# A change to a kernel

A Trainium2 kernel in raw Bass. Each change is traced through the code before it is run; then its result is given, and at the end why.

## The inputs

From the reference program:

~~~python
kernel_name = 'mk_xattn_ffn_d1_seqx_r8_6baa46'
~~~

The reference program's inputs, by name, type and shape:

~~~text
x: float32 [8, 256, 128]
ctx_1024: float32 [8, 256, 128]
L0_xattn_Wq: float32 [128, 128]
L0_xattn_bq: float32 [128]
L0_xattn_Wk: float32 [128, 128]
L0_xattn_bk: float32 [128]
L0_xattn_Wv: float32 [128, 128]
L0_xattn_bv: float32 [128]
L0_xattn_Wo: float32 [128, 128]
L0_xattn_bo: float32 [128]
L0_ffn_Wr: float32 [128, 8]
L0_ffn_br: float32 [8]
L0_ffn_W1: float32 [8, 128, 256]
L0_ffn_b1: float32 [8, 256]
L0_ffn_W2: float32 [8, 256, 128]
L0_ffn_b2: float32 [8, 128]
~~~

## The kernel

This version passes the check below. Parts that the changes do not touch are left out, as marked.

~~~python
import concourse.bass as bass
from concourse import mybir
from contextlib import ExitStack
F32 = mybir.dt.float32
F32R = mybir.dt.float32r
U32 = mybir.dt.uint32
ALU = mybir.AluOpType
ACT = mybir.ActivationFunctionType
AX = mybir.AxisListType
B, S, D = 8, 256, 128
H, DK = 16, 8
E, DF = 8, 256
P = 128
NT = S // P
TILES = E * DF // P
HG = 8
SHIFT_ROW = 4 * DK
EPS = 1e-5
# ... lines 19 to 35 stand in the diff
        self.t, self.c = t, c
        self.n = 2 * t + c
        self.par = c % 2
    def back(self, lag):
# ... lines 40 to 45 stand in the diff
def wait_alone(eng, semaphore, value):
    if not isinstance(value, int):
        value = eng.to_reg(value)
        eng.wait_ge(semaphore, 1)
    eng.wait_ge(semaphore, value)
def steps(eng, one_step):
    first, last = LAG_D, B
# ... lines 53 to 59 left out
def xattn_moe(nc, x, ctx_in, Wq, bq, Wk, bk, Wv, bv, Wo, bo, Wr, br, W1, b1, W2, b2, out):
    es = ExitStack()
    with es:
        def sb(name, shape, dt=F32):
            return es.enter_context(nc.sbuf_tensor(name, shape, dt))
        def ps(name, shape):
            return es.enter_context(nc.psum_tensor(name, shape, F32))
        def sem(name):
            return es.enter_context(nc.semaphore(name))
# ... lines 69 to 72 left out
        inT = sb("inT", [P, 2, 2, S])
# ... lines 74 to 77 left out
        Qs = [sb(f"Qs{n}", [P, H, S], F32R) for n in range(2)]
# ... lines 79 to 87 stand in the diff
        ctxn = sb("ctxn", [P, NT, H, DK])
        ctxT = sb("ctxT", [P, S])
# ... lines 90 to 94 left out
        x2T = sb("x2T", [P, S])
        x2T_hi = sb("x2T_hi", [P, 2, S], F32R)
        x2T_lo = sb("x2T_lo", [P, 2, S], F32R)
        logits = sb("logits", [P, NT, E])
        top = sb("top", [P, NT, 8])
        top_i = sb("top_i", [P, NT, 8], U32)
        top_f = sb("top_f", [P, NT, 8])
        shifted = sb("shifted", [P, NT, E])
        pexp = sb("pexp", [P, NT, E])
        psum_e = sb("psum_e", [P, NT])
        rsum_e = sb("rsum_e", [P, NT])
        pick1 = sb("pick1", [P, NT, E])
        pick2 = sb("pick2", [P, NT, E])
        picked = sb("picked", [P, NT, E])
        cw = sb("cw", [P, NT, E])
# ... lines 110 to 115 stand in the diff
        eps = sb("eps", [P, NT])
        half = sb("half", [P, NT])
        expert_no = sb("expert_no", [P, E])
        wq = sb("wq", [P, D])
        wk = sb("wk", [P, D])
        wv = sb("wv", [P, D])
        wo = sb("wo", [P, D])
# ... lines 123 to 135 stand in the diff
        b2_in = sb("b2_in", [E, D])
        bias2 = sb("bias2", [E, D])
        s_bank = [ps(f"s_bank{n}", [P, NT, S]) for n in range(2)]
        m_bank = ps("m_bank", [P, NT, S])
        o_bank = ps("o_bank", [P, 2, S])
        z_bank = [ps(f"z_bank{n}", [P, 512]) for n in range(2)]
        y_bank = ps("y_bank", [P, 512])
        misc = ps("misc", [P, 512])
        cw_dram = nc.dram_tensor("cw_scratch", (2, E, S), F32, kind="Internal").ap()
        x0_loaded = sem("x0_loaded")
# ... lines 146 to 159 stand in the diff
        v_zero = sem("v_zero")
# ... lines 161 to 164 left out
        setup_bias2 = sem("setup_bias2")
# ... lines 166 to 171 left out
        xbo_ready = sem("xbo_ready")
# ... lines 173 to 178 left out
        v_ready = sem("v_ready")
        stacked = [sem("stacked0"), sem("stacked1")]
# ... lines 181 to 188 stand in the diff
        p_used = sem("p_used")
# ... lines 190 to 192 left out
        ctxn_ready = sem("ctxn_ready")
# ... lines 194 to 202 left out
        logits_ready = sem("logits_ready")
        route_step = sem("route_step")
# ... lines 205 to 209 left out
        cw_stored = sem("cw_stored")
# ... lines 211 to 288 stand in the diff
                                 x_all[:, bass.ds(NT * dd.n, NT), :]).then_inc(stored, 16)
            steps(sp, one_step)
            sp.wait_ge(stored, 16 * B)
        @block.gpsimd
        def _(pool):
            pool.memset(ident[:, :], 0.0).then_inc(ident_step, 1)
# ... lines 295 to 307 stand in the diff
                    .then_inc(vareps_ready[ln], 1)
                pool.wait_ge(vareps_ready[ln], b.n + 1)
# ... lines 310 to 316 stand in the diff
                    else:
                        pool.wait_ge(c_loaded, 16)
                    if not isinstance(a.n, int) or a.n >= 2:
                        pool.wait_ge(inT_ps, a.n - 1)
# ... lines 321 to 351 stand in the diff
                        act.wait_ge(s_ready, n + 1)
                        if s % 4 == 0 and (not isinstance(bb.n, int) or bb.n > 0 or s >= P_BUFS):
# ... lines 354 to 361 stand in the diff
                    if s == MISC["inT"] and a.live():
                        act.wait_ge(inT_ps, a.n + 1)
                        act.activation(inT[:, a.par, :, :], misc[:, :].rearrange("p (w t) -> p w t", w=2),
                                       ACT.Copy).then_inc(inT_ready, 1)
                    if s == MISC["qk"] and a.live():
# ... lines 367 to 371 left out
                    if s == MISC["x2T"] and cc.live():
                        act.wait_ge(x2T_ps, cc.n + 1)
                        act.activation(x2T[:, :], misc[:, 0:S], ACT.Copy).then_inc(x2T_copy, 1)
                        act.activation(x2T_hi[:, cc.par, :], misc[:, 0:S], ACT.Copy).then_inc(x2T_copy, 1)
                    if s == MISC["router"] + 1 and cc.live():
# ... lines 377 to 389 stand in the diff
            steps(act, one_step)
# ... lines 391 to 400 stand in the diff
                    last = dve.bn_stats(stats[:, ln, t, :], src(t))
# ... lines 402 to 405 left out
            def normalise(b, ln, src, dst, done):
                dve.wait_ge(rstd_ready[ln], b.n + 1)
# ... lines 408 to 417 stand in the diff
                return x_all[:, bass.ds(NT * b.n, NT), :]
            def route(b):
                links = [0]
                def link(ins):
                    links[0] += 1
                    ins.then_inc(route_step, 1)
# ... lines 424 to 430 stand in the diff
                dve.tensor_tensor(shifted[:, :, :], logits[:, :, :], top[:, :, 0:1].broadcast_to([P, NT, E]),
                                  ALU.subtract).then_inc(shifted_ready, 1)
                dve.max_index(top_i[:, 0, :], top[:, 0, :], logits[:, 0, :])
                link(dve.max_index(top_i[:, 1, :], top[:, 1, :], logits[:, 1, :]))
                link(dve.tensor_copy(top_f[:, :, :], top_i[:, :, :]))
                dve.wait_ge(pexp_ready, b.n + 1)
                link(dve.tensor_reduce(psum_e[:, :], pexp[:, :, :], AX.X, ALU.add))
                link(dve.reciprocal(rsum_e[:, :], psum_e[:, :]))
                for t in range(NT):
                    for pick, k in ((pick1, 0), (pick2, 1)):
                        ins = dve.scalar_tensor_tensor(pick[:, t, :], expert_no[:, :], top_f[:, t, k:k + 1],
                                                       pexp[:, t, :], op0=ALU.is_equal, op1=ALU.mult)
                        if k == 1:
                            link(ins)
                link(dve.tensor_tensor(picked[:, :, :], pick1[:, :, :], pick2[:, :, :], ALU.add))
                dve.tensor_tensor(cw[:, :, :], picked[:, :, :],
                                  rsum_e[:, :].rearrange("p (t o) -> p t o", o=1).broadcast_to([P, NT, E]),
                                  ALU.mult).then_inc(cw_ready, 1)
                assert links[0] == ROUTE_CHAIN
            def one_step(i):
# ... lines 451 to 460 stand in the diff
                            dve.wait_ge(cw_b_ready, 16 * dd.n + 16)
# ... lines 462 to 475 stand in the diff
                        dve.reciprocal(rden[:, :, :], heads[:, :, :, DK]).then_inc(rden_ready, 1)
                        dve.wait_ge(rden_ready, cc.n + 1)
                        dve.tensor_tensor(ctxn[:, :, :, :], heads[:, :, :, 0:DK],
                                          rden[:, :, :].rearrange("p t (h o) -> p t h o", o=1)
# ... lines 480 to 485 stand in the diff
                        dve.tensor_tensor(x_batch(cc), misc[:, 0:S].rearrange("p (t d) -> p t d", t=NT),
                                          x_batch(cc), ALU.add).then_inc(x2_ready, 1)
# ... lines 488 to 491 left out
                    if s == MISC["qk"] and a.live():
                        dve.wait_ge(qk_hi_ready, 2 * a.n + 2)
                        for n, (w_c, hi, lo) in enumerate(((bq_c, q_hi, q_lo), (bk_c, k_hi, k_lo))):
                            dve.scalar_tensor_tensor(lo[:, a.par, :], misc[:, n * S:(n + 1) * S], w_c[:, :],
                                                     hi[:, a.par, :].bitcast(F32), op0=ALU.add,
                                                     op1=ALU.subtract).then_inc(qk_lo_ready, 1)
                    if s == MISC["x2T"] and cc.live():
                        dve.wait_ge(x2T_copy, 2 * cc.n + 2)
                        dve.tensor_tensor(x2T_lo[:, cc.par, :], misc[:, 0:S], x2T_hi[:, cc.par, :].bitcast(F32),
                                          ALU.subtract).then_inc(x2T_ready, 1)
                    if s == MISC["router"] and cc.live():
                        route(cc)
                    if s == MISC["v"] and m.live():
                        dve.wait_ge(v_ps, m.n + 1)
                        if static and m.n == 0:
                            dve.wait_ge(v_cols_ready, 1)
# ... lines 508 to 520 stand in the diff
                                      x_batch(dd), ALU.add).then_inc(out_ready, 1)
                if static and i.n == 0:
                    key_rows(1)
                    dve.memset(v_pad[:, :, :, :, :], 0.0).then_inc(v_zero, 1)
                    dve.wait_ge(v_zero, 1)
                    ones = v_pad[:, :, :, :, :].rearrange("p b t (k j) e -> p (b t k) j e", j=2)
                    for j in range(2):
# ... lines 528 to 549 stand in the diff
                if last_use[0]:
                    name, b = last_use[0]
                    pe.wait_ge(*(taken[name](b) if name in taken else b))
            def transpose(dst, src):
                return pe.transpose(dst, src, ident[0:src.shape[0], 0:src.shape[0]])
            def misc_use(name, b):
                bank_taken()
# ... lines 557 to 565 stand in the diff
                    for t in range(NT):
                        for g in range(2):
                            c = (t * 2 + g) * P
                            last = transpose(misc[:, c:c + P], oT[:, g, t * P:(t + 1) * P])
                    last.then_inc(heads_ps, 1)
                elif name == "ctxT":
                    pe.wait_ge(ctxn_ready, b.n + 1)
# ... lines 573 to 575 left out
                elif name == "wo":
                    pe.wait_ge(ctxT_ready, b.n + 1)
                    pe.wait_ge(wtail_loaded, 16 * LOADS_TAIL)
# ... lines 579 to 582 left out
                elif name == "inT":
                    pe.wait_ge(xn_ready, NT * b.n + NT)
                    pe.wait_ge(c_cur_ready, b.n + 1)
                    for w, src in enumerate((xn, c_cur)):
                        for t in range(NT):
                            c = w * S + t * P
                            last = transpose(misc[:, c:c + P], src[:, b.par, t, :])
# ... lines 590 to 601 stand in the diff
                    last.then_inc(v_ps, 1)
                elif name == "x2T":
                    pe.wait_ge(x2n_ready, NT * b.n + NT)
                    for t in range(NT):
                        last = transpose(misc[:, t * P:(t + 1) * P], x2n[:, t, :])
                    last.then_inc(x2T_ps, 1)
                elif name == "router":
                    pe.wait_ge(x2T_copy, 2 * b.n + 1)
                    for t in range(NT):
                        last = pe.matmul(misc[:, t * E:(t + 1) * E], x2T[:, t * P:(t + 1) * P], wr[:, :],
                                         start=True, stop=True)
                    last.then_inc(router_ps, 1)
                elif name == "cwT":
                    pe.wait_ge(cw_ready, b.n + 1)
# ... lines 616 to 658 stand in the diff
                            last = pe.matmul(s_bank[s % 2][:, k, :], Ks[bb.par][:, h, k * P:(k + 1) * P],
# ... lines 660 to 680 stand in the diff
                        b = i.back(MISC_LAG[name])
                        if slot == s and b.live():
                            misc_use(name, b)
# ... lines 684 to 703 stand in the diff
# ... lines 704 to 738 left out
~~~

## The check

Each version is built for the chip and then run in the instruction-level simulator with its race detector on. The run must end, and the outputs must be finite and agree with the reference within bounds. A version can fail by a data race, a semaphore race, a deadlock, NaN or inf, wrong values, a read of memory that it has not written, or a refusal by the build. The simulator fills memory that was never written with NaN and refuses most reads of bytes that still belong to an earlier tile. The race detector takes semaphore waits and drains, with what follows from them, as order. Queue order serves between TensorE's matmuls and transposes, except in the row-tile case below; on another engine it does not order a compute instruction's write after an earlier compute instruction's read, whatever the distance. It also counts as data races, when nothing orders them, two engines on one PSUM bank and 32-partition quadrant, reads included; two matmuls from different row tiles of one tiling mode into one bank and quadrant; and two Pool instructions in which different Q7 cores both read or both write the same 16 partitions, the cores being counted from each operand's start partition. A wait on an engine's compute instruction covers its earlier compute instructions. Most reads of SBUF or PSUM bytes last written under another tensor's name are refused, padding included.

## Change 1, to the kernel above

~~~diff
--- before.py
+++ after.py
@@ -19,17 +19,18 @@
 EXP_SCALE = float(DK) ** -0.5
 P_BUFS = 8
 G_BUFS = 4
-W2_LAG = 2
+W2_LAG = 3
 SLOTS = 16
 LAG_A, LAG_M, LAG_B, LAG_C, LAG_D = 0, 1, 2, 3, 4
 STEPS = B + LAG_D
-MISC = {"shift1": 0, "heads": 1, "ctxT": 2, "wo": 3, "inT": 4, "qk": 5, "x2T": 6, "router": 7,
+MISC = {"heads": 1, "ctxT": 2, "wo": 3, "inT": 4, "qk": 5, "x2T": 6, "router": 7,
         "v": 8, "shift0": 9, "cwT": 10}
-MISC_LAG = {"shift1": LAG_B, "heads": LAG_C, "ctxT": LAG_C, "wo": LAG_C, "inT": LAG_A, "qk": LAG_A,
+MISC_LAG = {"shift1": LAG_M, "heads": LAG_C, "ctxT": LAG_C, "wo": LAG_C, "inT": LAG_A, "qk": LAG_A,
             "x2T": LAG_C, "router": LAG_C, "v": LAG_M, "shift0": LAG_M, "cwT": LAG_C}
+BIAS2_SLOT = 8
 SETUP_STEP = 1
-LOADS_QKV, LOADS_W2, LOADS_TAIL = 5 + NT, 3, 2 + 2 * NT
-STACK_DMAS, SHIFT_DMAS = 9, 2
+LOADS_QK, LOADS_V, LOADS_W2, LOADS_TAIL = 4, 2, 3, 4
+PARTS_DMAS = 8
 ROUTE_CHAIN = 8
 class Batch:
     def __init__(self, t, c):
@@ -40,6 +41,10 @@
         return Batch(self.t, self.c - lag)
     def live(self):
         return not isinstance(self.n, int) or 0 <= self.n < B
+def stack_dmas(n):
+    return PARTS_DMAS * n + (max(n - 2, 0) if isinstance(n, int) else n - 2)
+def m_turn(n):
+    return 3 if isinstance(n, int) and n + LAG_M < LAG_D else 1
 def head_of(n):
     g, j, c = n // HG, n // 4 % 2, n % 4
     return g * HG + c * 2 + j
@@ -79,9 +84,9 @@
         Ks = [sb(f"Ks{n}", [P, H, S], F32R) for n in range(2)]
         v_pad = sb("v_pad", [P, 2, NT, H, 32])
         negm = sb("negm", [P, 2, NT, H])
-        sh_hi = sb("sh_hi", [HG, 2, S], F32R)
-        sh_lo = sb("sh_lo", [HG, 2, S], F32R)
-        zero_rows = sb("zero_rows", [2, HG * S])
+        negm_parts = sb("negm_parts", [P, 2, NT, 2, HG], F32R)
+        shift_rows = sb("shift_rows", [2 * HG, 2, S], F32R)
+        zero_rows = sb("zero_rows", [2 * HG, S])
         probs = sb("probs", [P, P_BUFS, NT, S])
         oT = sb("oT", [P, 2, S])
         rden = sb("rden", [P, NT, H])
@@ -110,6 +115,8 @@
         cwT = sb("cwT", [E, 2, S])
         cw_b = sb("cw_b", [P, 2, E, S])
         g_t = sb("g_t", [P, G_BUFS, S])
+        g_hi = sb("g_hi", [P, G_BUFS, S], F32R)
+        g_lo = sb("g_lo", [P, G_BUFS, S], F32R)
         yT = sb("yT", [P, S])
         ident = sb("ident", [P, P])
         empty_turn = sb("empty_turn", [P, 1])
@@ -123,13 +130,15 @@
         wr = sb("wr", [P, E])
         bq_c = sb("bq_c", [P, 1])
         bk_c = sb("bk_c", [P, 1])
-        bv_b = sb("bv_b", [P, NT, D])
-        bo_b = sb("bo_b", [P, NT, D])
-        br_b = sb("br_b", [P, NT, E])
-        w1_in = sb("w1_in", [P, TILES, P])
+        bv_b = sb("bv_b", [P, 1, D])
+        bo_b = sb("bo_b", [P, 1, D])
+        br_b = sb("br_b", [P, 1, E])
         w1_hi = sb("w1_hi", [P, TILES, P], F32R)
         w1_lo = sb("w1_lo", [P, TILES, P], F32R)
-        w2 = sb("w2", [P, TILES, P])
+        w2_hi = sb("w2_hi", [P, TILES, P], F32R)
+        w2_lo = sb("w2_lo", [P, TILES, P], F32R)
+        w1_in, w2_in = (cw_b[:, n, :, :].rearrange("p e s -> p (e s)").rearrange("p (n d) -> p n d", d=P)
+                        for n in range(2))
         b1_in = sb("b1_in", [P, TILES])
         b1_neg = sb("b1_neg", [P, TILES])
         b1_cols = sb("b1_cols", [P, TILES, E])
@@ -146,14 +155,15 @@
         x_loaded = sem("x_loaded")
         c0_loaded = sem("c0_loaded")
         c_loaded = sem("c_loaded")
-        wqkv_loaded = sem("wqkv_loaded")
+        wqk_loaded = sem("wqk_loaded")
+        wv_loaded = sem("wv_loaded")
         wtail_loaded = sem("wtail_loaded")
         w1_loaded = sem("w1_loaded")
         w2_loaded = sem("w2_loaded")
         const_ready = sem("const_ready")
         ident_step = sem("ident_step")
-        w1_hi_ready = sem("w1_hi_ready")
-        w1_ready = sem("w1_ready")
+        w_hi_ready = sem("w_hi_ready")
+        w_lo_ready = sem("w_lo_ready")
         q_rows_ready = sem("q_rows_ready")
         k_zero = sem("k_zero")
         k_rows_ready = sem("k_rows_ready")
@@ -181,8 +191,9 @@
         m_ready = sem("m_ready")
         negm_ready = sem("negm_ready")
         shift_ps = [sem("shift0_ps"), sem("shift1_ps")]
-        shift_hi = [sem("shift0_hi"), sem("shift1_hi")]
-        shift_lo = [sem("shift0_lo"), sem("shift1_lo")]
+        parts_hi = [sem("parts0_hi"), sem("parts1_hi")]
+        parts_ready = [sem("parts0_ready"), sem("parts1_ready")]
+        shift_ready = [sem("shift0_ready"), sem("shift1_ready")]
         shifts_in = [sem("shift0_in"), sem("shift1_in")]
         s_ready = sem("s_ready")
         p_ready = sem("p_ready")
@@ -211,78 +222,88 @@
         cw_b_ready = sem("cw_b_ready")
         z_ready = sem("z_ready")
         g_ready = sem("g_ready")
+        g_hi_ready = sem("g_hi_ready")
+        g_lo_ready = sem("g_lo_ready")
         y_ready = sem("y_ready")
         y_taken = sem("y_taken")
         out_ps = sem("out_ps")
         out_ready = sem("out_ready")
         stored = sem("stored")
         block = es.enter_context(nc.Block())
+        def m_scores(b, h):
+            if m_turn(b.n) == 1:
+                return m_bank[:, :, :]
+            n = (H * b.n + h) % m_turn(b.n)
+            return m_bank[:, :, :] if n == 0 else z_bank[n - 1][:, :].rearrange("p (t s) -> p t s", t=NT)
         @block.sync
         def _(sp):
             sp.dma_start(x_all[:, 0:NT, :], x[:, 0:NT, :]).then_inc(x0_loaded, 16)
             sp.dma_start(c_all[:, 0:NT, :], ctx_in[:, 0:NT, :]).then_inc(c0_loaded, 16)
-            sp.dma_start(wq[:, :], Wq).then_inc(wqkv_loaded, 16)
-            sp.dma_start(wk[:, :], Wk).then_inc(wqkv_loaded, 16)
-            sp.dma_start(wv[:, :], Wv).then_inc(wqkv_loaded, 16)
-            sp.dma_start(bq_c[:, :], bq).then_inc(wqkv_loaded, 16)
-            sp.dma_start(bk_c[:, :], bk).then_inc(wqkv_loaded, 16)
-            for t in range(NT):
-                sp.dma_start(bv_b[:, t, :], bv.broadcast_to([P, D])).then_inc(wqkv_loaded, 16)
+            sp.dma_start(wq[:, :], Wq).then_inc(wqk_loaded, 16)
+            sp.dma_start(wk[:, :], Wk).then_inc(wqk_loaded, 16)
+            sp.dma_start(bq_c[:, :], bq).then_inc(wqk_loaded, 16)
+            sp.dma_start(bk_c[:, :], bk).then_inc(wqk_loaded, 16)
             sp.dma_start(x_all[:, NT:, :], x[:, NT:, :]).then_inc(x_loaded, 16)
             sp.dma_start(c_all[:, NT:, :], ctx_in[:, NT:, :]).then_inc(c_loaded, 16)
-            for t in range(NT):
-                sp.dma_start(bo_b[:, t, :], bo.broadcast_to([P, D])).then_inc(wtail_loaded, 16)
-                sp.dma_start(br_b[:, t, :], br.broadcast_to([P, E])).then_inc(wtail_loaded, 16)
-            sp.dma_start(wo[:, :], Wo).then_inc(wtail_loaded, 16)
-            sp.dma_start(wr[:, :], Wr).then_inc(wtail_loaded, 16)
-            sp.dma_start(w1_in[:, :, :], W1).then_inc(w1_loaded, 16)
-            sp.dma_start(w2[:, :, :], W2).then_inc(w2_loaded, 16)
-            sp.dma_start(b1_in[:, :], b1).then_inc(w2_loaded, 16)
-            sp.dma_start(b2_in[:, :], b2).then_inc(w2_loaded, 16)
+            def later_loads():
+                sp.dma_start(wv[:, :], Wv).then_inc(wv_loaded, 16)
+                sp.dma_start(bv_b[:, 0, :], bv.broadcast_to([P, D])).then_inc(wv_loaded, 16)
+                sp.dma_start(bo_b[:, 0, :], bo.broadcast_to([P, D])).then_inc(wtail_loaded, 16)
+                sp.dma_start(br_b[:, 0, :], br.broadcast_to([P, E])).then_inc(wtail_loaded, 16)
+                sp.dma_start(wo[:, :], Wo).then_inc(wtail_loaded, 16)
+                sp.dma_start(wr[:, :], Wr).then_inc(wtail_loaded, 16)
+                sp.dma_start(w1_in, W1).then_inc(w1_loaded, 16)
+                sp.dma_start(w2_in, W2).then_inc(w2_loaded, 16)
+                sp.dma_start(b1_in[:, :], b1).then_inc(w2_loaded, 16)
+                sp.dma_start(b2_in[:, :], b2).then_inc(w2_loaded, 16)
             def stack(b, g):
                 heads = slice(HG * g, HG * (g + 1))
                 rows = slice(64 * g, 64 * g + 64)
                 sp.wait_ge(qk_lo_ready, 2 * b.n + 2)
                 if isinstance(b.n, int) and b.n < 2:
-                    sp.wait_ge(q_rows_ready, b.n + 1)
-                    sp.wait_ge(k_rows_ready, b.n + 1)
+                    sp.wait_ge(q_rows_ready, 2 * b.n + g + 1)
+                    sp.wait_ge(k_rows_ready, 2 * b.n + g + 1)
                 for r, (q, k) in enumerate(((q_hi, k_hi), (q_hi, k_lo), (q_lo, k_hi), (q_lo, k_lo))):
                     part = slice(DK * r, DK * (r + 1))
                     sp.dma_start(Qs[b.par][part, heads, :].bitcast(F32), q[rows, b.par, :].bitcast(F32))\
                       .then_inc(stacked[g], 16)
                     sp.dma_start(Ks[b.par][part, heads, :].bitcast(F32), k[rows, b.par, :].bitcast(F32))\
                       .then_inc(stacked[g], 16)
-                sp.dma_start(Qs[b.par][SHIFT_ROW:SHIFT_ROW + 2, heads, :].bitcast(F32), zero_rows[:, :])\
-                  .then_inc(stacked[g], 16)
+                if not isinstance(b.n, int) or b.n >= 2:
+                    sp.dma_start(Qs[b.par][SHIFT_ROW:SHIFT_ROW + 2, heads, :].bitcast(F32), zero_rows[:, :])\
+                      .then_inc(stacked[g], 16)
             def shift(b, g):
                 heads = slice(HG * g, HG * (g + 1))
-                sp.wait_ge(shift_lo[g], b.n + 1)
-                for r, part in enumerate((sh_hi, sh_lo)):
-                    row = slice(SHIFT_ROW + r, SHIFT_ROW + r + 1)
-                    sp.dma_start(Qs[b.par][row, heads, :].bitcast(F32), part[:, g, :].bitcast(F32))\
-                      .then_inc(shifts_in[g], 16)
+                sp.wait_ge(shift_ready[g], b.n + 1)
+                sp.dma_start(Qs[b.par][SHIFT_ROW:SHIFT_ROW + 2, heads, :].bitcast(F32),
+                             shift_rows[:, g, :].bitcast(F32)).then_inc(shifts_in[g], 16)
             def one_step(i):
                 a, m, bb, cc, dd = (i.back(lag) for lag in (LAG_A, LAG_M, LAG_B, LAG_C, LAG_D))
-                if bb.live():
-                    shift(bb, 1)
                 if a.live():
                     if bb.live():
                         sp.wait_ge(s_ready, H * bb.n + HG)
                     stack(a, 0)
+                if isinstance(i.n, int) and i.n == 0:
+                    stack(a, 1)
+                    later_loads()
                 if m.live():
                     shift(m, 0)
                 if cc.live():
                     sp.wait_ge(cwT_ready, cc.n + 1)
+                    if isinstance(cc.n, int) and cc.n == 0:
+                        sp.wait_ge(w_lo_ready, 2)
                     if not isinstance(cc.n, int) or cc.n >= 1:
                         sp.wait_ge(cw_b_ready, 16 * cc.n)
                     sp.dma_start(cw_dram[cc.par], cwT[:, cc.par, :]).then_inc(cw_stored, 16)
                     sp.wait_ge(cw_stored, 16 * cc.n + 16)
                     sp.dma_start(cw_b[:, cc.par, :, :],
                                  cw_dram[cc.par:cc.par + 1].broadcast_to([P, E, S])).then_inc(cw_b_ready, 16)
-                if a.live():
+                if a.live() and not (isinstance(i.n, int) and i.n == 0):
                     if bb.live():
                         sp.wait_ge(s_ready, H * bb.n + H)
                     stack(a, 1)
+                if m.live():
+                    shift(m, 1)
                 if dd.live():
                     wait_alone(sp, out_ready, dd.n + 2)
                     sp.dma_start(out[:, bass.ds(NT * dd.n, NT), :],
@@ -295,13 +316,14 @@
             pool.wait_ge(ident_step, 1)
             pool.affine_select(out=ident[:, :], in_=ident[:, :], compare_op=ALU.not_equal, fill=1.0,
                                base=0, pattern=[[-1, P]], channel_multiplier=1).then_inc(ident_step, 1)
-            pool.memset(Qs[0][:, :, :].bitcast(F32), 0.0).then_inc(q_rows_ready, 1)
             pool.memset(half[:, :], -0.5)
             pool.memset(eps[:, :], EPS)
-            pool.memset(zero_rows[:, :], 0.0)
             for e in range(E):
-                pool.memset(expert_no[:, e:e + 1], float(e))
-            pool.memset(b1_cols[:, :, :], 0.0).then_inc(const_ready, 1)
+                last = pool.memset(expert_no[:, e:e + 1], float(e))
+            last.then_inc(const_ready, 1)
+            def query_rows(n):
+                for g in range(2):
+                    pool.memset(Qs[n][:, HG * g:HG * (g + 1), :].bitcast(F32), 0.0).then_inc(q_rows_ready, 1)
             def inverse_root(b, ln):
                 pool.wait_ge(aggr_ready[ln], NT * b.n + NT)
                 pool.tensor_tensor(var_eps[:, ln, :], mv[:, ln, :, 1], eps[:, :], ALU.add)\
@@ -310,7 +332,7 @@
                 pool.tensor_tensor(rstd[:, ln, :], var_eps[:, ln, :], half[:, :], ALU.pow)\
                     .then_inc(rstd_ready[ln], 1)
             def one_step(i):
-                a, cc = i.back(LAG_A), i.back(LAG_C)
+                a, cc, dd = (i.back(lag) for lag in (LAG_A, LAG_C, LAG_D))
                 if a.live():
                     if isinstance(a.n, int) and a.n == 0:
                         pool.wait_ge(c0_loaded, 16)
@@ -321,31 +343,51 @@
                     pool.tensor_copy(c_cur[:, a.par, :, :], c_all[:, bass.ds(NT * a.n, NT), :])\
                         .then_inc(c_cur_ready, 1)
                     inverse_root(a, 0)
+                    if isinstance(i.n, int) and i.n == 0:
+                        query_rows(0)
                     pool.wait_ge(wtail_loaded, 16 * LOADS_TAIL)
                     pool.wait_ge(xn_ready, NT * a.n + NT)
                     xb = x_all[:, bass.ds(NT * a.n, NT), :]
-                    pool.tensor_tensor(xb, xb, bo_b[:, :, :], ALU.add).then_inc(xbo_ready, 1)
+                    pool.tensor_tensor(xb, xb, bo_b[:, :, :].broadcast_to([P, NT, D]), ALU.add)\
+                        .then_inc(xbo_ready, 1)
                 if isinstance(i.n, int) and i.n == 0:
-                    pool.memset(Qs[1][:, :, :].bitcast(F32), 0.0).then_inc(q_rows_ready, 1)
+                    query_rows(1)
+                    pool.memset(zero_rows[:, :], 0.0)
+                    pool.memset(b1_cols[:, :, :], 0.0).then_inc(const_ready, 1)
                 if isinstance(i.n, int) and i.n == SETUP_STEP:
                     pool.wait_ge(w2_loaded, 16 * LOADS_W2)
+                    pool.wait_ge(const_ready, 2)
                     for e in range(E):
                         last = pool.tensor_copy(b1_cols[:, 2 * e:2 * e + 2, e], b1_in[:, 2 * e:2 * e + 2])
                     last.then_inc(b1_cols_ready, 1)
-                if cc.live():
-                    inverse_root(cc, 1)
+                    for k, (w_lo, w_in, w_hi) in enumerate(((w1_lo, w1_in, w1_hi), (w2_lo, w2_in, w2_hi))):
+                        pool.wait_ge(w_hi_ready, k + 1)
+                        if k == 1:
+                            pool.wait_ge(setup_bias2, 1)
+                        pool.tensor_tensor(w_lo[:, :, :], w_in, w_hi[:, :, :].bitcast(F32), ALU.subtract)\
+                            .then_inc(w_lo_ready, 1)
+                for s in range(SLOTS):
+                    if s == 4 and cc.live():
+                        inverse_root(cc, 1)
+                    if dd.live():
+                        pool.wait_ge(g_hi_ready, TILES * dd.n + s + 1)
+                        pool.tensor_tensor(g_lo[:, s % G_BUFS, :], g_t[:, s % G_BUFS, :],
+                                           g_hi[:, s % G_BUFS, :].bitcast(F32), ALU.subtract)\
+                            .then_inc(g_lo_ready, 1)
             pool.wait_ge(const_ready, 1)
             steps(pool, one_step)
         @block.scalar
         def _(act):
-            def split_hi(b, g):
+            def take_shift(b, g):
                 act.wait_ge(shift_ps[g], b.n + 1)
-                act.activation(sh_hi[:, g, :], misc[0:HG, 0:S], ACT.Copy).then_inc(shift_hi[g], 1)
+                act.activation(shift_rows[:, g, :], misc[0:2 * HG, 0:S], ACT.Copy).then_inc(shift_ready[g], 1)
             def one_step(i):
                 a, m, bb, cc, dd = (i.back(lag) for lag in (LAG_A, LAG_M, LAG_B, LAG_C, LAG_D))
                 if isinstance(i.n, int) and i.n == SETUP_STEP:
                     act.wait_ge(w1_loaded, 16)
-                    act.activation(w1_hi[:, :, :], w1_in[:, :, :], ACT.Copy).then_inc(w1_hi_ready, 1)
+                    act.activation(w1_hi[:, :, :], w1_in, ACT.Copy).then_inc(w_hi_ready, 1)
+                    act.wait_ge(w2_loaded, 16 * LOADS_W2)
+                    act.activation(w2_hi[:, :, :], w2_in, ACT.Copy).then_inc(w_hi_ready, 1)
                 for s in range(SLOTS):
                     if bb.live():
                         n = H * bb.n + s
@@ -354,8 +396,10 @@
                             act.wait_ge(p_used, 4 * bb.n + s // 4 + 1 - P_BUFS // 4)
                         act.activation(probs[:, s % P_BUFS, :, :], s_bank[s % 2][:, :, :], ACT.Exp,
                                        scale=EXP_SCALE).then_inc(p_ready, 1)
-                    if s == MISC["shift1"] and bb.live():
-                        split_hi(bb, 1)
+                    if dd.live():
+                        act.wait_ge(g_ready, TILES * dd.n + s + 1)
+                        act.activation(g_hi[:, s % G_BUFS, :], g_t[:, s % G_BUFS, :], ACT.Copy)\
+                           .then_inc(g_hi_ready, 1)
                     if s == MISC["ctxT"] and cc.live():
                         act.wait_ge(ctxT_ps, cc.n + 1)
                         act.activation(ctxT[:, :], misc[:, 0:S], ACT.Copy).then_inc(ctxT_ready, 1)
@@ -377,13 +421,15 @@
                         act.wait_ge(shifted_ready, cc.n + 1)
                         act.activation(pexp[:, :, :], shifted[:, :, :], ACT.Exp).then_inc(pexp_ready, 1)
                     if s == MISC["shift0"] and m.live():
-                        split_hi(m, 0)
+                        take_shift(m, 0)
                     if s == MISC["cwT"] and cc.live():
                         act.wait_ge(cwT_ps, cc.n + 1)
                         act.activation(cwT[:, cc.par, :], misc[0:E, 0:S], ACT.Copy).then_inc(cwT_ready, 1)
                 if dd.live():
                     act.wait_ge(y_ready, dd.n + 1)
                     act.activation(yT[:, :], y_bank[:, 0:S], ACT.Copy).then_inc(y_taken, 1)
+                if m.live():
+                    take_shift(m, 1)
                 if bb.live():
                     act.wait_ge(p_used, 4 * bb.n + 4)
                     act.activation(oT[:, :, :], o_bank[:, :, :], ACT.Copy).then_inc(o_taken, 1)
@@ -391,10 +437,12 @@
         @block.vector
         def _(dve):
             def key_rows(n):
-                dve.memset(Ks[n][:, :, :].bitcast(F32), 0.0).then_inc(k_zero, 1)
-                dve.wait_ge(k_zero, n + 1)
-                dve.memset(Ks[n][SHIFT_ROW:SHIFT_ROW + 2, :, :].bitcast(F32), 1.0).then_inc(k_rows_ready, 1)
-            key_rows(0)
+                for g in range(2):
+                    heads = slice(HG * g, HG * (g + 1))
+                    dve.memset(Ks[n][:, heads, :].bitcast(F32), 0.0).then_inc(k_zero, 1)
+                    dve.wait_ge(k_zero, 2 * n + g + 1)
+                    dve.memset(Ks[n][SHIFT_ROW:SHIFT_ROW + 2, heads, :].bitcast(F32), 1.0)\
+                       .then_inc(k_rows_ready, 1)
             dve.memset(empty_turn[:, :], 0.0).then_inc(out_ready, 1)
             def statistics(b, ln, src):
                 for t in range(NT):
@@ -408,10 +456,13 @@
                 for t in range(NT):
                     dve.tensor_scalar(dst(t), src(t), mv[:, ln, t, 0:1], rstd[:, ln, t:t + 1],
                                       ALU.subtract, ALU.mult).then_inc(done, 1)
-            def split_lo(b, g):
-                dve.wait_ge(shift_hi[g], b.n + 1)
-                dve.tensor_tensor(sh_lo[:, g, :], misc[0:HG, 0:S], sh_hi[:, g, :].bitcast(F32), ALU.subtract)\
-                   .then_inc(shift_lo[g], 1)
+            def split_maxima(b, g):
+                whole = negm[:, b.par, :, HG * g:HG * (g + 1)]
+                wait_alone(dve, negm_ready, H * b.n + HG * (g + 1))
+                dve.tensor_copy(negm_parts[:, g, :, 0, :], whole).then_inc(parts_hi[g], 1)
+                dve.wait_ge(parts_hi[g], b.n + 1)
+                dve.tensor_tensor(negm_parts[:, g, :, 1, :], whole, negm_parts[:, g, :, 0, :].bitcast(F32),
+                                  ALU.subtract).then_inc(parts_ready[g], 1)
             def x_tile(b):
                 return lambda t: x_all[:, bass.ds(NT * b.n + t, 1), :]
             def x_batch(b):
@@ -424,7 +475,7 @@
                     dve.wait_ge(route_step, ROUTE_CHAIN * b.n + links[0])
                 dve.wait_ge(router_ps, b.n + 1)
                 dve.tensor_tensor(logits[:, :, :], misc[:, 0:NT * E].rearrange("p (t e) -> p t e", t=NT),
-                                  br_b[:, :, :], ALU.add).then_inc(logits_ready, 1)
+                                  br_b[:, :, :].broadcast_to([P, NT, E]), ALU.add).then_inc(logits_ready, 1)
                 wait_alone(dve, logits_ready, b.n + 1)
                 dve.max(out=top[:, 0, :], in_=logits[:, 0, :])
                 link(dve.max(out=top[:, 1, :], in_=logits[:, 1, :]))
@@ -451,10 +502,6 @@
                 a, m, bb, cc, dd = (i.back(lag) for lag in (LAG_A, LAG_M, LAG_B, LAG_C, LAG_D))
                 static = isinstance(i.n, int)
                 for s in range(SLOTS):
-                    if m.live():
-                        dve.wait_ge(m_ready, H * m.n + s + 1)
-                        dve.tensor_reduce(negm[:, m.par, :, s], m_bank[:, :, :], AX.X, ALU.max, negate=True)\
-                           .then_inc(negm_ready, 1)
                     if dd.live():
                         dve.wait_ge(z_ready, TILES * dd.n + s + 1)
                         if s == 0:
@@ -462,14 +509,18 @@
                         dve.scalar_tensor_tensor(g_t[:, s % G_BUFS, :], z_bank[s % 2][:, 0:S], b1_neg[:, s:s + 1],
                                                  cw_b[:, dd.par, s // 2, :], op0=ALU.max, op1=ALU.mult)\
                            .then_inc(g_ready, 1)
+                    if m.live():
+                        dve.wait_ge(m_ready, H * m.n + s + 1)
+                        dve.tensor_reduce(negm[:, m.par, :, s], m_scores(m, s), AX.X, ALU.max, negate=True)\
+                           .then_inc(negm_ready, 1)
+                        if s % HG == HG - 1:
+                            split_maxima(m, s // HG)
                     if s == 0 and a.live():
                         if static and a.n == 0:
                             dve.wait_ge(x0_loaded, 16)
                         else:
                             dve.wait_ge(x_loaded, 16)
                         statistics(a, 0, x_tile(a))
-                    if s == MISC["shift1"] and bb.live():
-                        split_lo(bb, 1)
                     if s == MISC["heads"] and cc.live():
                         dve.wait_ge(heads_ps, cc.n + 1)
                         heads = misc[:, :].rearrange("p (t h e) -> p t h e", t=NT, h=H)
@@ -480,6 +531,8 @@
                                           .broadcast_to([P, NT, H, DK]), ALU.mult).then_inc(ctxn_ready, 1)
                     if s == 2 and a.live():
                         normalise(a, 0, x_tile(a), lambda t: xn[:, a.par, t, :], xn_ready)
+                        if static and i.n == 0:
+                            key_rows(0)
                     if s == MISC["wo"] and cc.live():
                         dve.wait_ge(wo_ps, cc.n + 1)
                         dve.wait_ge(xbo_ready, cc.n + 1)
@@ -508,13 +561,11 @@
                         for j in range(2):
                             cols = slice(16 * j, 16 * j + DK)
                             ins = dve.tensor_tensor(
-                                v_pad[:, m.par, :, :, :].rearrange("p t (k j) e -> p (t k) j e", j=2)[:, :, j, cols],
-                                misc[:, 0:S].rearrange("p (a j d) -> p a j d", j=2, d=DK)[:, :, j, :],
-                                bv_b[:, :, :].rearrange("p t (k j d) -> p (t k) j d", j=2, d=DK)[:, :, j, :],
-                                ALU.add)
+                                v_pad[:, m.par, :, :, :].rearrange("p t (k j) e -> p t k j e", j=2)[:, :, :, j, cols],
+                                misc[:, 0:S].rearrange("p (t k j d) -> p t k j d", t=NT, j=2, d=DK)[:, :, :, j, :],
+                                bv_b[:, :, :].rearrange("p o (k j d) -> p o k j d", j=2, d=DK)[:, :, :, j, :]
+                                .broadcast_to([P, NT, H // 2, DK]), ALU.add)
                         ins.then_inc(v_ready, 1)
-                    if s == MISC["shift0"] and m.live():
-                        split_lo(m, 0)
                 if dd.live():
                     dve.wait_ge(out_ps, dd.n + 1)
                     dve.tensor_tensor(x_batch(dd), y_bank[:, 0:S].rearrange("p (t d) -> p t d", t=NT),
@@ -528,22 +579,19 @@
                         ins = dve.memset(ones[:, :, j, 16 * j + DK:16 * j + DK + 1], 1.0)
                     ins.then_inc(v_cols_ready, 1)
                 if static and i.n == SETUP_STEP:
-                    dve.wait_ge(w1_hi_ready, 1)
-                    dve.tensor_tensor(w1_lo[:, :, :], w1_in[:, :, :], w1_hi[:, :, :].bitcast(F32), ALU.subtract)\
-                       .then_inc(w1_ready, 1)
                     dve.wait_ge(w2_loaded, 16 * LOADS_W2)
                     dve.tensor_scalar(b1_neg[:, :], b1_in[:, :], -1.0, None, ALU.mult).then_inc(b1_neg_ready, 1)
-                if static and i.n == SETUP_STEP + 1:
+                if static and i.n == SETUP_STEP:
                     dve.wait_ge(setup_bias2, 1)
                     dve.tensor_tensor(bias2[:, :], misc[0:E, 0:D], b2_in[:, :], ALU.add).then_inc(bias2_ready, 1)
             steps(dve, one_step)
         @block.tensor
         def _(pe):
-            taken = {"shift1": lambda b: (shift_lo[1], b.n + 1), "heads": lambda b: (ctxn_ready, b.n + 1),
+            taken = {"shift1": lambda b: (shift_ready[1], b.n + 1), "heads": lambda b: (ctxn_ready, b.n + 1),
                      "ctxT": lambda b: (ctxT_ready, b.n + 1), "wo": lambda b: (x2_ready, b.n + 1),
                      "inT": lambda b: (inT_ready, b.n + 1), "qk": lambda b: (qk_lo_ready, 2 * b.n + 2),
                      "x2T": lambda b: (x2T_ready, b.n + 1), "router": lambda b: (logits_ready, b.n + 1),
-                     "v": lambda b: (v_ready, b.n + 1), "shift0": lambda b: (shift_lo[0], b.n + 1),
+                     "v": lambda b: (v_ready, b.n + 1), "shift0": lambda b: (shift_ready[0], b.n + 1),
                      "cwT": lambda b: (cwT_ready, b.n + 1)}
             last_use = [None]
             def bank_taken():
@@ -557,9 +605,10 @@
                 last_use[0] = (name, b)
                 if name in ("shift0", "shift1"):
                     g = int(name[-1])
-                    pe.wait_ge(negm_ready, H * b.n + HG * (g + 1))
+                    pe.wait_ge(parts_ready[g], b.n + 1)
                     for t in range(NT):
-                        last = transpose(misc[0:HG, t * P:(t + 1) * P], negm[:, b.par, t, g * HG:(g + 1) * HG])
+                        last = transpose(misc[0:2 * HG, t * P:(t + 1) * P],
+                                         negm_parts[:, g, t, :, :].rearrange("p r h -> p (r h)").bitcast(F32))
                     last.then_inc(shift_ps[g], 1)
                 elif name == "heads":
                     pe.wait_ge(o_taken, b.n + 1)
@@ -590,12 +639,13 @@
                     last.then_inc(inT_ps, 1)
                 elif name == "qk":
                     pe.wait_ge(inT_ready, b.n + 1)
-                    pe.wait_ge(wqkv_loaded, 16 * LOADS_QKV)
+                    pe.wait_ge(wqk_loaded, 16 * LOADS_QK)
                     for n, w in enumerate((wq, wk)):
                         last = pe.matmul(misc[:, n * S:(n + 1) * S], w[:, :], inT[:, b.par, n, :],
                                          start=True, stop=True)
                     last.then_inc(qk_ps, 1)
                 elif name == "v":
+                    pe.wait_ge(wv_loaded, 16 * LOADS_V)
                     for t in range(NT):
                         last = pe.matmul(misc[:, t * P:(t + 1) * P], inT[:, b.par, 1, t * P:(t + 1) * P], wv[:, :],
                                          start=True, stop=True)
@@ -616,43 +666,52 @@
                     for t in range(NT):
                         last = transpose(misc[0:E, t * P:(t + 1) * P], cw[:, t, :])
                     last.then_inc(cwT_ps, 1)
-            def hidden(b, n):
+            def hidden(b, n, m):
                 if n == 0:
                     pe.wait_ge(x2T_ready, b.n + 1)
-                    pe.wait_ge(w1_ready, 1)
+                    pe.wait_ge(w_lo_ready, 2)
+                    if m.live():
+                        pe.wait_ge(negm_ready, H * m.n)
+                if n >= 2:
+                    pe.wait_ge(g_ready, TILES * b.n + n - 1)
                 z = z_bank[n % 2][:, 0:S]
                 for k, (w, xT) in enumerate(((w1_hi, x2T_hi), (w1_hi, x2T_lo), (w1_lo, x2T_hi))):
                     last = pe.matmul(z, w[:, n, :], xT[:, b.par, :], start=k == 0, stop=k == 2)
                 last.then_inc(z_ready, 1)
             def down(b, n):
-                pe.wait_ge(g_ready, TILES * b.n + n + 1)
-                last = pe.matmul(y_bank[:, 0:S], w2[:, n, :], g_t[:, n % G_BUFS, :], start=False,
-                                 stop=n == TILES - 1)
+                pe.wait_ge(g_lo_ready, TILES * b.n + n + 1)
+                if n == 0:
+                    pe.wait_ge(out_ready, b.n + 1)
+                for k, (w, g) in enumerate(((w2_lo, g_hi), (w2_hi, g_hi), (w2_hi, g_lo))):
+                    last = pe.matmul(y_bank[:, 0:S], w[:, n, :], g[:, n % G_BUFS, :],
+                                     start=n == 0 and k == 0, stop=n == TILES - 1 and k == 2)
                 if n == TILES - 1:
                     last.then_inc(y_ready, 1)
-            def values(b, q):
-                pe.wait_ge(p_ready, H * b.n + 4 * q + 4)
+            def values(b, q, key_tiles=range(NT)):
+                if key_tiles[0] == 0:
+                    pe.wait_ge(p_ready, H * b.n + 4 * q + 4)
                 if q == 0:
                     pe.wait_ge(v_ready, b.n + 1)
                     if not isinstance(b.n, int) or b.n > 0:
                         pe.wait_ge(o_taken, b.n)
                 g, j = q // 2, q % 2
-                for k in range(NT):
+                for k in key_tiles:
                     for c in range(4):
                         n = 4 * q + c
                         last = pe.matmul(o_bank[32 * c:32 * c + 32, g, :], v_pad[:, b.par, k, head_of(n), :],
                                          probs[:, n % P_BUFS, k, :], start=j == 0 and k == 0,
                                          stop=j == 1 and k == NT - 1)
-                last.then_inc(p_used, 1)
+                if key_tiles[-1] == NT - 1:
+                    last.then_inc(p_used, 1)
             def one_step(i):
                 a, m, bb, cc, dd = (i.back(lag) for lag in (LAG_A, LAG_M, LAG_B, LAG_C, LAG_D))
                 if not isinstance(i.n, int):
-                    last_use[0] = None
+                    last_use[0] = ("shift1", bb)
                 for s in range(SLOTS):
                     if bb.live():
                         h = head_of(s)
                         if s % HG == 0:
-                            pe.wait_ge(shifts_in[s // HG], 16 * SHIFT_DMAS * (bb.n + 1))
+                            pe.wait_ge(shifts_in[s // HG], 16 * (bb.n + 1))
                         if not isinstance(bb.n, int) or H * bb.n + s >= 2:
                             pe.wait_ge(p_ready, H * bb.n + s - 1)
                         for k in range(NT):
@@ -660,21 +719,22 @@
                                              Qs[bb.par][:, h, :], start=True, stop=True)
                         last.then_inc(s_ready, 1)
                     if dd.live():
-                        if s == 0:
+                        if s >= W2_LAG:
+                            down(dd, s - W2_LAG)
+                        hidden(dd, s, m)
+                        if s == BIAS2_SLOT:
                             pe.wait_ge(cwT_ready, dd.n + 1)
                             pe.wait_ge(bias2_ready, 1)
-                            pe.wait_ge(out_ready, dd.n + 1)
-                            pe.matmul(y_bank[:, 0:S], bias2[:, :], cwT[:, dd.par, :], start=True, stop=False)
-                        if s >= W2_LAG:
-                            down(dd, s - W2_LAG)
-                        hidden(dd, s)
+                            pe.matmul(y_bank[:, 0:S], bias2[:, :], cwT[:, dd.par, :], start=False, stop=False)
                     if m.live():
                         if s % HG == 0:
-                            pe.wait_ge(stacked[s // HG], 16 * STACK_DMAS * (m.n + 1))
-                        if not isinstance(m.n, int) or H * m.n + s >= 1:
-                            pe.wait_ge(negm_ready, H * m.n + s)
+                            pe.wait_ge(stacked[s // HG], 16 * stack_dmas(m.n + 1))
+                        ahead = m_turn(m.n) - 1
+                        if not isinstance(m.n, int) or H * m.n + s > ahead:
+                            pe.wait_ge(negm_ready, H * m.n + s - ahead)
+                        scores = m_scores(m, s)
                         for t in range(NT):
-                            last = pe.matmul(m_bank[:, t, :], Qs[m.par][:, s, t * P:(t + 1) * P],
+                            last = pe.matmul(scores[:, t, :], Qs[m.par][:, s, t * P:(t + 1) * P],
                                              Ks[m.par][:, s, :], start=True, stop=True)
                         last.then_inc(m_ready, 1)
                     for name, slot in MISC.items():
@@ -684,20 +744,26 @@
                     if bb.live() and s in (5, 9, 13):
                         values(bb, s // 4 - 1)
                 if dd.live():
-                    for n in range(TILES - W2_LAG, TILES):
+                    for n in range(TILES - W2_LAG, TILES - 1):
                         down(dd, n)
                 if bb.live():
-                    values(bb, 3)
+                    values(bb, 3, range(0, 1))
+                if dd.live():
+                    down(dd, TILES - 1)
+                if m.live():
+                    misc_use("shift1", m)
+                if bb.live():
+                    values(bb, 3, range(1, NT))
                 if dd.live():
                     pe.wait_ge(y_taken, dd.n + 1)
                     for t in range(NT):
                         last = transpose(y_bank[:, t * P:(t + 1) * P], yT[:, t * P:(t + 1) * P])
                     last.then_inc(out_ps, 1)
-                if isinstance(i.n, int) and i.n == SETUP_STEP + 1:
+                if isinstance(i.n, int) and i.n == SETUP_STEP:
                     bank_taken()
                     pe.wait_ge(b1_cols_ready, 1)
                     for n in range(TILES):
-                        last = pe.matmul(misc[0:E, 0:D], b1_cols[:, n, :], w2[:, n, :], start=n == 0,
+                        last = pe.matmul(misc[0:E, 0:D], b1_cols[:, n, :], w2_in[:, n, :], start=n == 0,
                                          stop=n == TILES - 1)
                     last.then_inc(setup_bias2, 1)
                     last_use[0] = ("setup", (bias2_ready, 1))
~~~

### Trace

1. Hunks in order.
- Constants: W2_LAG 2 to 3; "shift1" leaves MISC, its lag becomes LAG_M; "router" stays 7; BIAS2_SLOT; load counts; `stack_dmas`, `m_turn`.
- Buffers: negm_parts, shift_rows and zero_rows [16, 256] replace sh_hi, sh_lo and the old zero_rows; g_hi, g_lo, w2_hi, w2_lo are new; w1_in and w2_in become views of cw_b; bias tiles shrink.
- Semaphores: wqk/wv_loaded, w_hi/w_lo_ready, parts_*, shift_ready, g_hi_ready, g_lo_ready.
- `m_scores`: score banks rotate over m_bank and z_bank. SP: loads split, one shift DMA, zero rows only for batch 2 on, shift(m, 1) late.
- Pool: query_rows, w_lo subtractions, g_lo per slot. ACT: take_shift, w_hi copies, g_hi per slot. DVE: key_rows by halves, split_maxima, slot order g then maximum, v_pad add.
- PE: shift transposes of 16 rows, hidden/down with three products, bias in slot 8, values in two parts, setup in step 1.

2. Space. Per partition: w1_in −8192, w2 to w2_hi/w2_lo +8192, zero_rows 8192 to 1024, sh_hi/sh_lo to shift_rows −2048, g_hi/g_lo +8192, negm_parts +256, bias tiles −1056. The sum falls by 1824 bytes.

3. Can z_bank be overwritten while DVE still reads it? `m_turn` gives 3 for m.n = 0, 1, 2, so ahead = 2. Head N waits for negm_ready N−2, which covers reductions 0..N−3; head N−3 used the same bank. N = 3 waits for 1, N = 47 for 45. At step 4, m.n = 3 waits for 48+s, and `pe.wait_ge(negm_ready, H * m.n)` = 48 precedes the first hidden write. These lines close it.

4. Stack counts. For m.n = 0, stack_dmas(1) = 8; for m.n = 1, 16; for m.n = 2, 24+1 = 25. SP issues 8, 8, 9, so the counts agree. Can stack(1, 1) fill stacked[1] early in step 1? SP first passes shift(0, 0), which needs PE slot 9, and PE waits on stacked[1] at slot 8, earlier. No race there.

5. Zero and one rows. q_rows_ready rises 1, 2, 3, 4 in the order Qs[0] g0, g1, Qs[1] g0, g1; the wait is 2*b.n+g+1. k_zero and k_rows_ready count alike. In step 0 Pool runs query_rows(0) before the wtail wait, and SP needs only that before `later_loads()`, so the loads get issued. zero_rows is first read for batch 2; qk_lo_ready 6 follows c_cur_ready 3, a Pool instruction later than the memset.

6. Shift path. negm_parts[:, g, t] viewed as 16 columns transposes to misc rows 0..7 hi and 8..15 lo. The DMA to rows 32:34 by 8 heads takes them in the order row, head, column, which matches. Is shift_rows overwritten while its DMA reads? The next transpose of group g follows PE's wait for shifts_in[g] at s = 0 or 8, so ACT is behind it. negm_parts is rewritten only after an m_ready from PE matmuls behind the transposes.

7. cw_b as weight staging. Loads land under cw_b. ACT waits for w1_loaded and w2_loaded, Pool for w_hi_ready and setup_bias2 before w_lo_ready 2, and SP waits for `w_lo_ready, 2` at cc.n = 0 before the first cw_b DMA. Could step 1 stall? Pool has issued c_cur and rstd for batch 1 before it waits for setup_bias2, so PE reaches the end of step 1. That part runs through.

8. Steps 1 to 3 have dd not live, so the new g_hi block does nothing in them. In step 3 route(0) waits for pexp_ready 1; ACT slot 8 needs only exp(8) and shifted_ready 1. It proceeds.

9. Step 4: cc.n = 1, dd.n = 0, bb.n = 2, m.n = 3. The new ACT block stands near the top of each slot: `act.wait_ge(g_ready, TILES * dd.n + s + 1)`. Slot 0 needs 1, slot 7 needs 8. DVE issues g for slot s at the head of its slot s, so slots 0 to 7 supply 1 to 8. Consumers in ACT slots 1 to 7 come after g of the same slot, which DVE issues first. For x2T at slot 6, ACT needs g_ready 7, and DVE gives that before it waits for x2T_copy. Those slots pass.

10. Does slot 8 pass too? pexp is written under `if s == MISC["router"] + 1 and cc.live():`, that is s = 8, and it stands below the new block. ACT must therefore first meet g_ready 0+8+1 = 9. DVE's ninth g comes at the head of DVE slot 8. Before that DVE runs `if s == MISC["router"] and cc.live(): route(cc)` in slot 7, and route contains `dve.wait_ge(pexp_ready, b.n + 1)` = 2. pexp_ready is then 1 from batch 0, and its only increment is the ACT instruction behind the g_ready wait.

11. Could another way break the loop? g_ready is incremented only by the DVE scalar_tensor_tensor. DVE waits in its own stream before slot 8, and ACT waits in its own stream before pexp. ScalarE and VectorE queues are strict FIFO, as the Trainium skill's PSUM page states, so neither passes its wait. The cycle is ACT (g_ready 9) on DVE (pexp_ready 2) on ACT. PE cannot help: z_ready 9 may be met, yet DVE is not at that wait. The cycle depends on no timing. The old code had no g_ready wait in ACT, so pexp was free of it.

12. Remaining places. down(n) at slot n+3 waits for g_lo_ready n+1, through ACT and Pool slot n; that is fine up to slot 7 and stuck once n = 8. g_t reuse after 4 tiles lies behind g_ready, z_ready and PE's g_lo_ready waits. y_bank starts with `start=n == 0 and k == 0`, and the bias adds with start=False at slot 8 after down(5), with its bits set. In the v_pad add both inputs are [P, 2, 8, 8], one from PSUM and one from SBUF, legal for VectorE.

13. Weighing. No race or unwritten read shows in steps 0 to 3, nor any build refusal in the printed lines. The lines of `steps` are left out, but any step with cc and dd both live has the cycle. The forecast is a hang at step 4, slot 7 on DVE and slot 8 on ACT, certain on every schedule.

Verdict before the run: it deadlocks (chance of passing: 3 in 100).

### Result

The version deadlocked.

~~~text
DeadlockException: Deadlock detected!
simulate(): machine quiescent with 13 timeline(s) still parked — deadlock:
  Core 0: ACT waits for DVE, DVE waits for ACT.
  The program has branches, so an instruction said to be still to come may never run.
  Core 0: ACT is stuck at I-992 (Activation, kernel.py:401): g_ready (Sem180) is 8 and must be >= 9. DVE I-1747 (TensorScalarPtr, kernel.py:509) adds 1 on each pass of its loop, and DVE is stuck in that loop at I-1914; 95 more instructions would add to it.
  Core 0: DVE is stuck at I-1914 (TensorReduce, kernel.py:488): pexp_ready (Sem173) is 1 and must be >= 2. ACT I-994 (Activation, kernel.py:422) would add 1, but comes 1 instruction after I-992, where ACT is stuck; 4 more instructions would add to it.
  Core 0: SP is stuck at I-204 (DMACopy, kernel.py:278): shi
~~~

## Trying a fix

Step 10 of the trace names this cycle. ACT I-992 is the new g_hi block of slot 8, waiting for `g_ready` 9 at 8. DVE I-1914 is the psum_e reduction in `route`, waiting for `pexp_ready` 2 at 1. The printed message is cut at SP. A repair can free pexp from g_ready 9.

~~~diff
--- before.py
+++ after.py
@@ -397,4 +397,7 @@
                         act.activation(probs[:, s % P_BUFS, :, :], s_bank[s % 2][:, :, :], ACT.Exp,
                                        scale=EXP_SCALE).then_inc(p_ready, 1)
+                    if s == MISC["router"] + 1 and cc.live():
+                        act.wait_ge(shifted_ready, cc.n + 1)
+                        act.activation(pexp[:, :, :], shifted[:, :, :], ACT.Exp).then_inc(pexp_ready, 1)
                     if dd.live():
                         act.wait_ge(g_ready, TILES * dd.n + s + 1)
@@ -418,7 +421,4 @@
                         act.activation(x2T[:, :], misc[:, 0:S], ACT.Copy).then_inc(x2T_copy, 1)
                         act.activation(x2T_hi[:, cc.par, :], misc[:, 0:S], ACT.Copy).then_inc(x2T_copy, 1)
-                    if s == MISC["router"] + 1 and cc.live():
-                        act.wait_ge(shifted_ready, cc.n + 1)
-                        act.activation(pexp[:, :, :], shifted[:, :, :], ACT.Exp).then_inc(pexp_ready, 1)
                     if s == MISC["shift0"] and m.live():
                         take_shift(m, 0)
~~~

In slot 8 ACT now needs only exp(8) and `shifted_ready`, which DVE raises earlier in `route`, before its wait for `pexp_ready`. DVE then reaches the ninth g, and ACT its `g_ready` wait. Counts and space stay the same. The other ACT copies DVE awaits need only a g already issued in the same slot. The remaining risk is a fault after slot 8, in the loop's later steps or its unprinted exit, that the deadlock hid. Chance of passing: 84 in 100.

The patched version passed the check.

The pass confirms that the deadlock is gone and that no second fault showed behind it; the patched version was not run on a chip. The patch cures the fault and keeps every part of the change. In ACT's stream `g_hi` of slot 8 now stands behind the wait for `shifted_ready` and behind pexp. Moving the `pexp_ready` wait of `route`, with what follows it there, behind DVE's g of slot 8 would also break this cycle.

## Why change 1 failed

The deciding rule is in the code: each engine's stream keeps its order, and each wait's only supplier lies behind the other wait. The Trainium skill's page on hangs lists unsatisfiable semaphore waits as a cause, so a chip would hang too (not run).

In the starting kernel the wait for pexp inside `route` was safe, because ACT had no g_ready wait.

The trace in hindsight. The forecast was right. Step 10 decided it, with step 11 closing the cycle. Step 5's "SP needs only that before `later_loads()`" holds for Pool's part alone: `stack(0, 0)` and `stack(0, 1)` also wait there for `qk_lo_ready` and `k_rows_ready`. Its conclusion that the loads get issued stands.

The space sum of −1824 bytes, the stack counts 8, 16 and 25, and the waits 1 and 45 in the score rotation all recount.

The failing run settles that steps 0 to 3 do not stall, as steps 7 and 8 expected. The pass of the patched version, which keeps the rotation, the staging of weights in cw_b and the count of stack DMAs, also supports steps 3 to 7 under the checker. Step 13 names the left-out lines of `steps` but does not rest on them.

To carry over. When a per-slot wait on one engine's product is added ahead of existing work in another engine's stream, look in the producer's stream for a wait, direct or through other engines, on that existing work placed before the same slot's product, and count both at the first step where both batches are live.
